# A change to a kernel

A Trainium2 kernel in Tile for eight cores. Each change is traced through the code before it is run; then its result is given, and at the end why.

## The inputs

From the reference program:

~~~python
kernel_name = 'mk_early_fusion_d1_tok_img768_r4_d3c0bb'
~~~

The reference program's inputs, by name, type and shape, before any split over the cores:

~~~text
x: bfloat16 [16, 3, 224, 224]
txt: bfloat16 [16, 128, 192]
L0_tok_W: bfloat16 [192, 768]
L0_tok_b: bfloat16 [192]
L0_tok_class_token: bfloat16 [192]
L0_tok_pos_emb: bfloat16 [197, 192]
L0_attn_sc_token: bfloat16 [1, 196, 192]
L0_attn_W_qkv: bfloat16 [192, 576]
L0_attn_W_proj: bfloat16 [192, 192]
L0_attn_b_proj: bfloat16 [192]
L0_ffn_gate_w: bfloat16 [8, 192]
L0_ffn_w1: bfloat16 [8, 192, 768]
L0_ffn_b1: bfloat16 [8, 768]
L0_ffn_w2: bfloat16 [8, 768, 192]
L0_ffn_b2: bfloat16 [8, 192]
~~~

## The kernel

This version passes the check below.

~~~python
from contextlib import ExitStack
import concourse.bass as bass
from concourse import mybir
from concourse.masks import make_identity, make_upper_triangular
BF = mybir.dt.bfloat16
F32 = mybir.dt.float32
I32 = mybir.dt.int32
AF = mybir.ActivationFunctionType
OP = mybir.AluOpType
AX = mybir.AxisListType
D, H, DH, E, HID = 192, 12, 16, 8, 768
NT = (99, 98, 128)
OFF = (226, 0, 98)
NQ, NK = 325, 521
QT = ((0, 128), (128, 128), (256, 69))
KT = ((0, 128), (128, 128), (256, 128), (384, 128), (512, 9))
def input_shard_spec():
    return {
        "x": (("core_a", "core_b", "hbm"), None, None, None),
        "txt": (("core_a", "core_b", "hbm"), None, None),
    }
def kernel(tc, ins, outs):
    nc = tc.nc
    out = outs[0][:]
    ins = {n: v[:] for n, v in ins.items()}
    with tc.sbuf_pool(name="const", bufs=1) as cp:
        k = load_inputs(tc, nc, ins, cp)
        mine = cp.tile([128, 6, D], BF, name="mine")
        good = fast(tc, nc, k, mine, cp)
        n_good = nc.values_load(good, min_val=0, max_val=128)
        with tc.If(n_good < 128):
            slow(tc, nc, k, mine)
        every = cp.tile([128, 8, 6 * D], BF, name="every")
        with tc.collective(replica_groups=[list(range(8))], shared_outs=[every[:]], sems=1) as cc:
            (recv,) = cc.sems
            cc.remote_dma_broadcast_einops(every[:], mine[:].rearrange("p a d -> p (a d)"), remote_sem=recv,
                                           repeat="R p f -> S p R f")
            cc.wait_inc(recv, 16, acquire=[every[:]])
        ov = out.rearrange("(r s) n d -> n r s d", s=2)
        ev = every[:].rearrange("p r (s t d) -> p r s t d", s=2, t=3)
        for s in range(2):
            nc.sync.dma_start(out=ov[1:99, :, s, :], in_=ev[0:98, :, s, 0, :])
            nc.scalar.dma_start(out=ov[0:1, :, s, :], in_=ev[98:99, :, s, 0, :])
            nc.scalar.dma_start(out=ov[99:197, :, s, :], in_=ev[0:98, :, s, 1, :])
            nc.sync.dma_start(out=ov[197:325, :, s, :], in_=ev[0:128, :, s, 2, :])
class K:
    pass
def row(v):
    return v.rearrange("(o d) -> o d", o=1)
def load_inputs(tc, nc, ins, cp):
    k = K()
    k.ins = ins
    x = ins["x"]
    k.x = [cp.tile([96, 14, 224], BF, name="x_sb%d" % b) for b in range(2)]
    def load_x(b, hh, eng):
        for c in range(3):
            src = x[b, c].rearrange("(g q) w -> q g w", q=16)
            eng.dma_start(out=k.x[b][32 * c + hh:32 * c + 32:2, :, 0:216], in_=src[:, :, 8 * hh:8 * hh + 216])
    k.w = cp.tile([96, 2, 768], BF, name="w_sb")
    nc.scalar.dma_start(out=k.w[:], in_=ins["L0_tok_W"].rearrange("(a p) f -> p a f", p=96))
    load_x(0, 0, nc.sync)
    load_x(0, 1, nc.scalar)
    k.txt = cp.tile([128, 2, D], BF, name="txt")
    nc.sync.dma_start(out=k.txt[:], in_=ins["txt"].rearrange("b n d -> n b d"))
    k.ident = cp.tile([128, 128], BF, name="ident")
    make_identity(nc, k.ident[:])
    k.pos = cp.tile([128, 2, D], BF, name="pos")
    pe = ins["L0_tok_pos_emb"]
    nc.gpsimd.dma_start(out=k.pos[0:98, 0, :], in_=pe[1:99, :])
    nc.gpsimd.dma_start(out=k.pos[98:99, 0, :], in_=pe[0:1, :])
    nc.gpsimd.dma_start(out=k.pos[0:98, 1, :], in_=pe[99:197, :])
    k.sc = cp.tile([98, 2, D], BF, name="sc")
    nc.scalar.dma_start(out=k.sc[:], in_=ins["L0_attn_sc_token"][0].rearrange("(a p) d -> p a d", p=98))
    wq = ins["L0_attn_W_qkv"].rearrange("(a p) f -> p a f", p=96)
    k.wqk = cp.tile([96, 2, 4, 128], BF, name="wqk")
    nc.vector.memset(k.wqk[:, :, :, 96:128], 0.0)
    k.wv = cp.tile([96, 2, D], BF, name="wv")
    for a in range(2):
        nc.sync.dma_start(out=k.wqk[:, a, :, 0:96], in_=wq[:, a, 0:2 * D].rearrange("p (i f) -> p i f", f=96))
    nc.sync.dma_start(out=k.wv[:], in_=wq[:, :, 2 * D:3 * D])
    k.bmov = cp.tile([96, D], BF, name="bmov")
    nc.vector.memset(k.bmov[:], 0.0)
    nc.scalar.dma_start(out=k.bmov[0:1, :], in_=row(ins["L0_tok_b"]))
    nc.scalar.dma_start(out=k.bmov[1:2, :], in_=row(ins["L0_tok_class_token"]))
    k.gw = cp.tile([8, D], BF, name="gw")
    nc.scalar.dma_start(out=k.gw[:], in_=ins["L0_ffn_gate_w"])
    load_x(1, 0, nc.sync)
    load_x(1, 1, nc.sync)
    k.wp = cp.tile([97, 2, D], BF, name="wp")
    nc.sync.dma_start(out=k.wp[0:96, :, :], in_=ins["L0_attn_W_proj"].rearrange("(a p) f -> p a f", p=96))
    nc.sync.dma_start(out=k.wp[96:97, 1, :], in_=row(ins["L0_attn_b_proj"]))
    k.w1 = cp.tile([97, E, 2, HID], BF, name="w1")
    k.w2 = cp.tile([128, E, 6, D], BF, name="w2")
    k.b2 = cp.tile([128, D], BF, name="b2")
    nc.vector.memset(k.b2[:], 0.0)
    nc.sync.dma_start(out=k.b2[0:8, :], in_=ins["L0_ffn_b2"])
    nc.sync.dma_start(out=k.w1[96:97, :, 1, :], in_=ins["L0_ffn_b1"].flatten().rearrange("(o e f) -> o e f", o=1, e=E))
    for e in range(0, E, 4):
        nc.sync.dma_start(out=k.w1[0:96, e:e + 4, :, :],
                          in_=ins["L0_ffn_w1"][e:e + 4].rearrange("e (a p) f -> p e a f", p=96))
        nc.sync.dma_start(out=k.w2[:, e:e + 4, :, :],
                          in_=ins["L0_ffn_w2"][e:e + 4].rearrange("e (a p) f -> p e a f", p=128))
    return k
def constants(tc, nc, k, cp):
    k.bst = cp.tile([96, 99], BF, name="bst")
    nc.vector.memset(k.bst[:], 0.0)
    nc.vector.memset(k.bst[0:2, 98:99], 1.0)
    nc.vector.memset(k.bst[0:1, 0:98], 1.0)
    nc.vector.memset(k.bst[0:1, 98:99], 0.0)
    k.hm = cp.tile([128, 6], F32, name="hm")
    nc.vector.reduce_sum(k.hm[:], k.ident[:, 0:96].rearrange("p (j d) -> p j d", d=16), axis=AX.X)
    k.bm = cp.tile([108, H], F32, name="bm")
    nc.vector.reduce_sum(k.bm[:], k.ident[0:108, 0:108].rearrange("p (j d) -> p j d", d=9), axis=AX.X)
    k.h0 = cp.tile([128, 6, D], F32, name="h0")
    k.h1 = cp.tile([128, 6, D], F32, name="h1")
    k.tri = cp.tile([128, 128], BF, name="tri")
    k.ones = cp.tile([128, 128], BF, name="ones")
    k.iota = cp.tile([128, 128], BF, name="iota")
    k.io = cp.tile([128, 128], F32, name="io")
    k.rec = cp.tile([128, 2, 2, 3, 6], F32, name="rec")
    k.pm = cp.tile([128, 2, 3, E], F32, name="pm")
def late_constants(nc, k, mine):
    make_upper_triangular(nc, k.tri[:])
    nc.gpsimd.memset(k.ones[:], 1.0)
    nc.gpsimd.iota(k.io[:], pattern=[[1, 128]], base=1, channel_multiplier=0, allow_small_or_imprecise_dtypes=True)
    nc.gpsimd.tensor_copy(k.iota[:], k.io[:])
    nc.gpsimd.memset(k.rec[:], 1.0)
    nc.gpsimd.memset(k.pm[:], 0.0)
    nc.gpsimd.memset(mine[:], 0.0)
def fast(tc, nc, k, mine, cp):
    nc.scalar.preload_act_table_set("natural_log_exp_and_others")
    constants(tc, nc, k, cp)
    with tc.sbuf_pool(name="f_one", bufs=1) as p1, tc.sbuf_pool(name="f_two", bufs=2) as p2, \
            tc.sbuf_pool(name="f_many", bufs=4) as pn, \
            tc.psum_pool(name="f_big", bufs=2) as pb, tc.psum_pool(name="f_acc", bufs=1) as pa, \
            tc.psum_pool(name="f_m", bufs=3) as pm, ExitStack() as ctx:
        f = K()
        f.p1, f.p2, f.pn, f.pb, f.pa, f.pm = p1, p2, pn, pb, pa, pm
        ctx.enter_context(tc.manual_schedule(engines={mybir.EngineType.PE, mybir.EngineType.Activation}))
        buffers(nc, f)
        weights_T(nc, k, f, cp)
        for s in range(2):
            nc.gpsimd.tensor_copy(k.h0[:, s * 3 + 2, :], k.txt[:, s, :])
        for _ in embed(nc, k, f, 0):
            pass
        shared_T(nc, k, f)
        pre = qkv(nc, k, f, 0)
        next(pre)
        shared_keys(nc, k, f)
        for _ in pre:
            pass
        late_constants(nc, k, mine)
        late_buffers(nc, f)
        side = Side()
        for s, i in attention(nc, k, f):
            if (s, i) == (0, 1):
                side.start(embed(nc, k, f, 1), qkv(nc, k, f, 1))
            elif (s, i) == (0, 21):
                side.drain()
            elif (s, i) == (1, 1):
                side.start(post(nc, k, f, 0))
            side.step()
        side.drain()
        side.start(post(nc, k, f, 1))
        for _ in experts(nc, k, f, 0, mine):
            side.step()
        side.drain()
        for _ in experts(nc, k, f, 1, mine):
            pass
        ok = p1.tile([128, 72 + 48], F32, name="ok")
        o1 = p1.tile([128, 72], F32, name="o1")
        rec = k.rec[:].rearrange("p a b c d -> p (a b c d)")
        nc.vector.tensor_scalar(o1[:], rec, 1e-30, None, OP.is_ge)
        nc.vector.scalar_tensor_tensor(ok[:, 0:72], rec, 1e20, o1[:], OP.is_le, OP.mult)
        nc.vector.tensor_scalar(ok[:, 72:120], k.pm[:].rearrange("p a b c -> p (a b c)"), 128.5, None, OP.is_le)
        okp = p1.tile([128, 1], F32, name="okp")
        nc.vector.tensor_reduce(okp[:], ok[:], axis=AX.X, op=OP.min)
        okb = p1.tile([128, 1], BF, name="okb")
        nc.vector.tensor_copy(okb[:], okp[:])
        pg = pm.tile([128, 512], F32, name="m")
        nc.tensor.matmul(pg[:, 0:1], k.ones[:], okb[:], start=True, stop=True)
        good = cp.tile([1, 1], I32, name="good")
        nc.vector.tensor_copy(good[:], pg[0:1, 0:1])
    return good[:]
class Side:
    def __init__(self):
        self.stages, self.wait = [], 0
    def start(self, *stages):
        self.stages, self.wait = list(stages), 0
    def step(self):
        while self.stages and self.wait <= 0:
            self.wait = next(self.stages[0], None)
            if self.wait is None:
                self.stages.pop(0)
                self.wait = 0
        self.wait -= 1
    def drain(self):
        for st in self.stages:
            for _ in st:
                pass
        self.stages = []
def buffers(nc, f):
    p1 = f.p1
    f.kT = [p1.tile([128, 2, NK + 7], BF, name="kT%d" % s) for s in range(2)]
    f.qm = [p1.tile([128, H, NQ + 3], BF, name="qm%d" % s) for s in range(2)]
    f.q = [p1.tile([128, 2, NQ + 3], BF, name="q%d" % s) for s in range(2)]
    f.va = [p1.tile([128, 3, H, 17], BF, name="va%d" % s) for s in range(2)]
    f.oT = [p1.tile([97, 2, NQ], BF, name="oT%d" % s) for s in range(2)]
    f.xn2 = [p1.tile([128, 3, D + 2], BF, name="xn2%d" % s) for s in range(2)]
    f.g = [p1.tile([128, 3, 128], BF, name="g%d" % s) for s in range(2)]
    f.lg = [p1.tile([128, 3, E], F32, name="lg%d" % s) for s in range(2)]
    f.o = [p1.tile([128, 3, D], BF, name="o%d" % s) for s in range(2)]
    f.kl = p1.tile([128, 2, H, 9], BF, name="kl")
    f.vs = p1.tile([128, H, 17], BF, name="vs")
    nc.vector.memset(f.vs[:, :, 16:17], 1.0)
    nc.vector.memset(f.kl[:], 0.0)
    for s in range(2):
        nc.vector.memset(f.va[s][:, :, :, 16:17], 1.0)
def late_buffers(nc, f):
    for s in range(2):
        nc.gpsimd.memset(f.oT[s][96:97, 1, :], 1.0)
        nc.gpsimd.memset(f.xn2[s][:, :, D:D + 2], 1.0)
        nc.gpsimd.memset(f.g[s][:], 0.0)
        nc.gpsimd.memset(f.lg[s][:], 0.0)
def weights_T(nc, k, f, cp):
    k.wT = cp.tile([96, 8, D], BF, name="wT")
    k.gwT = cp.tile([96, 2, 8], BF, name="gwT")
    k.scT = cp.tile([96, 2, 196], BF, name="scT")
    wv = k.w[:].rearrange("e a (q j) -> e a q j", j=8)
    for j2 in range(2):
        m = f.pm.tile([128, 512], F32, name="m")
        pt = m[:].bitcast(BF)
        for jj in range(4):
            for a in range(2):
                nc.tensor.transpose(pt[0:96, jj * D + a * 96:jj * D + (a + 1) * 96], wv[:, a, :, j2 * 4 + jj], k.ident[0:96, 0:96])
        nc.vector.tensor_copy(k.wT[:, 4 * j2:4 * j2 + 4, :].rearrange("p j d -> p (j d)"), pt[0:96, 0:4 * D])
def shared_T(nc, k, f):
    m = f.pm.tile([128, 512], F32, name="m")
    pc = m[:].bitcast(BF)
    for a in range(2):
        for i in range(2):
            nc.tensor.transpose(pc[0:96, a * 196 + i * 98:a * 196 + (i + 1) * 98], k.sc[:, i, a * 96:(a + 1) * 96], k.ident[0:98, 0:98])
        nc.tensor.transpose(pc[0:96, 400 + a * 8:408 + a * 8], k.gw[:, a * 96:(a + 1) * 96], k.ident[0:8, 0:8])
    nc.vector.tensor_copy(k.scT[:].rearrange("p a d -> p (a d)"), pc[0:96, 0:392])
    nc.vector.tensor_copy(k.gwT[:].rearrange("p a d -> p (a d)"), pc[0:96, 400:416])
def shared_keys(nc, k, f):
    f.vl = f.p1.tile([108, H, 17], BF, name="vl")
    xrep = f.p1.tile([96, 2, H, 9], BF, name="xrep")
    for a in range(2):
        nc.gpsimd.tensor_copy(xrep[:, a, :, :], k.scT[:, a:a + 1, 187:196].broadcast_to([96, H, 9]))
    for c in range(2):
        m = f.pm.tile([128, 512], F32, name="m")
        for a in range(2):
            nc.tensor.matmul(m[:, 0:196], k.wqk[:, a, 2 + c, :], k.scT[:, a, :], start=a == 0, stop=a == 1)
        nc.vector.tensor_copy(f.kT[0][:, c, NQ:NK], m[:, 0:196])
        nc.gpsimd.tensor_copy(f.kT[1][:, c, NQ:NK], f.kT[0][:, c, NQ:NK])
        nc.vector.tensor_mul(f.kl[:, c, 6 * c:6 * c + 6, :], f.kT[0][:, c:c + 1, 512:NK].broadcast_to([128, 6, 9]),
                             k.hm[:].unsqueeze(2).broadcast_to([128, 6, 9]))
    m = f.pm.tile([128, 512], F32, name="m")
    for a in range(2):
        nc.tensor.matmul(m[:, 0:D], k.scT[:, a, 59:187], k.wv[:, a, :], start=a == 0, stop=a == 1)
    nc.vector.tensor_copy(f.vs[:, :, 0:16], m[:, 0:D].rearrange("p (h d) -> p h d", d=16))
    m = f.pm.tile([128, 512], F32, name="m")
    for a in range(2):
        nc.tensor.matmul(m[0:108, 0:D], xrep[:, a, :, :].rearrange("p h j -> p (h j)"), k.wv[:, a, :],
                         start=a == 0, stop=a == 1)
    nc.vector.tensor_mul(f.vl[:, :, 0:16], m[0:108, 0:D].rearrange("p (h d) -> p h d", d=16),
                         k.bm[:].unsqueeze(2).broadcast_to([108, H, 16]))
    nc.vector.tensor_copy(f.vl[:, :, 16:17], k.bm[:].unsqueeze(2))
def embed(nc, k, f, s):
    xv = k.x[s][:].rearrange("p g (w j) -> p (g w) j", j=16)
    for t in range(2):
        m = f.pm.tile([128, 512], F32, name="m")
        n = NT[t]
        nc.tensor.matmul(m[0:n, 0:D], k.bst[:, 0:n], k.bmov[:], start=True, stop=False)
        for j in range(8):
            nc.tensor.matmul(m[0:98, 0:D], xv[:, t * 98:(t + 1) * 98, j], k.wT[:, j, :], start=False, stop=j == 7)
        nc.vector.tensor_add(k.h0[0:n, s * 3 + t, :], m[0:n, 0:D], k.pos[0:n, t, :])
        yield 1
def transposed(nc, k, f, src, dst):
    for a in range(2):
        m = f.pm.tile([128, 512], F32, name="m")
        pt = m[:].bitcast(BF)
        for t in range(3):
            n = NT[t]
            nc.tensor.transpose(pt[0:96, OFF[t]:OFF[t] + n], src[0:n, t, a * 96:(a + 1) * 96], k.ident[0:n, 0:n])
        nc.vector.tensor_copy(dst[0:96, a, 0:NQ], pt[0:96, 0:NQ])
def qkv(nc, k, f, s):
    xn = f.p2.tile([128, 3, D], BF, name="xn")
    layernorm(nc, f.p2, k.h0, s, xn, act=s == 0)
    xT = f.p2.tile([96, 2, 384], BF, name="xT")
    nc.gpsimd.tensor_copy(xT[:, :, NQ:384], k.scT[:, :, 0:59])
    yield 5
    transposed(nc, k, f, xn, xT)
    yield 2
    for c in range(2):
        m = f.pm.tile([128, 512], F32, name="m")
        for a in range(2):
            nc.tensor.matmul(m[:, 0:NQ], k.wqk[:, a, c, :], xT[:, a, 0:NQ], start=a == 0, stop=a == 1)
        if s == 0:
            nc.scalar.copy(f.q[s][:, c, 0:NQ], m[:, 0:NQ])
        else:
            nc.vector.tensor_copy(f.q[s][:, c, 0:NQ], m[:, 0:NQ])
        yield 1
        m = f.pm.tile([128, 512], F32, name="m")
        for a in range(2):
            nc.tensor.matmul(m[:, 0:NQ], k.wqk[:, a, 2 + c, :], xT[:, a, 0:NQ], start=a == 0, stop=a == 1)
        nc.vector.tensor_copy(f.kT[s][:, c, 0:NQ], m[:, 0:NQ])
        for j in range(6):
            nc.vector.tensor_scalar_mul(f.qm[s][:, 6 * c + j, 0:NQ], f.q[s][:, c, 0:NQ], k.hm[:, j:j + 1])
        yield 1
    for i in range(3):
        m = f.pm.tile([128, 512], F32, name="m")
        for a in range(2):
            nc.tensor.matmul(m[:, 0:D], xT[:, a, i * 128:(i + 1) * 128], k.wv[:, a, :], start=a == 0, stop=a == 1)
        nc.vector.tensor_copy(f.va[s][:, i, :, 0:16], m[:, 0:D].rearrange("p (h d) -> p h d", d=16))
        yield 1
def attention(nc, k, f):
    units = []
    for s in range(2):
        units.append((s, None, None, None))
        units += [(s, g, hp, kt) for g in range(2) for hp in range(3) for kt in range(4)]
    probs, acc = {}, [None]
    pl = [f.p2.tile([108, NQ], BF, name="pl") for s in range(2)]
    def scores(unit):
        s, g, hp, kt = unit
        u = f.pb.tile([128, 2, 512], F32, name="u")
        if g is None:
            for c in range(2):
                nc.tensor.matmul(u[0:108, 0, 0:NQ], f.kl[:, c, :, :].rearrange("p h j -> p (h j)"), f.q[s][:, c, 0:NQ],
                                 start=c == 0, stop=c == 1)
            nc.scalar.activation(pl[s][:], u[0:108, 0, 0:NQ], AF.Exp, scale=0.25)
            return
        for hh in range(2):
            nc.tensor.matmul(u[:, hh, 0:NQ], f.kT[s][:, g, kt * 128:(kt + 1) * 128], f.qm[s][:, 6 * g + 2 * hp + hh, 0:NQ],
                             start=True, stop=True)
        e = f.pn.tile([128, 2, NQ], BF, name="e")
        nc.scalar.activation(e[:], u[:, :, 0:NQ], AF.Exp, scale=0.25)
        probs[unit] = e
    def values(unit):
        s, g, hp, kt = unit
        if g is None:
            return
        if (hp, kt) == (0, 0):
            acc[0] = f.pa.tile([128, 3, 6, 17], F32, name="acc")
            for i, (q0, nq) in enumerate(QT):
                nc.tensor.matmul(acc[0][0:nq, i, :, :].rearrange("p h d -> p (h d)"), pl[s][:, q0:q0 + nq],
                                 f.vl[:, 6 * g:6 * g + 6, :].rearrange("p h d -> p (h d)"), start=i == 0, stop=False,
                                 skip_group_check=True)
        e = probs.pop(unit)
        for hh in range(2):
            h = 2 * hp + hh
            vv = f.va[s][:, kt, 6 * g + h, :] if kt < 3 else f.vs[:, 6 * g + h, :]
            for i, (q0, nq) in enumerate(QT):
                nc.tensor.matmul(acc[0][0:nq, i, h, :], e[:, hh, q0:q0 + nq], vv, start=False,
                                 stop=hp == 2 and kt == 3 and hh == 1, skip_group_check=True)
        if (hp, kt) == (2, 3):
            rec = k.rec[:, s, g, :, :]
            ao = f.p2.tile([128, 3, 6, 17], F32, name="ao")
            for i0, i1, n in ((0, 2, 128), (2, 3, 69)):
                nc.vector.tensor_copy(ao[0:n, i0:i1, :, :], acc[0][0:n, i0:i1, :, :])
            for i0, i1, n in ((0, 2, 128), (2, 3, 69)):
                nc.vector.reciprocal(rec[0:n, i0:i1, :], ao[0:n, i0:i1, :, 16])
                for i in range(i0, i1):
                    nc.vector.tensor_mul(f.o[s][0:n, i, 96 * g:96 * g + 96].rearrange("p (h d) -> p h d", d=16),
                                         ao[0:n, i, :, 0:16], rec[0:n, i, :].unsqueeze(2).broadcast_to([n, 6, 16]))
    scores(units[0])
    scores(units[1])
    for i, unit in enumerate(units):
        if i + 2 < len(units):
            scores(units[i + 2])
        values(unit)
        yield divmod(i, 25)
def post(nc, k, f, s):
    oT, xn, g = f.oT[s], f.xn2[s], f.g[s]
    for a in range(2):
        m = f.pm.tile([128, 512], F32, name="m")
        pt = m[:].bitcast(BF)
        for i, (q0, nq) in enumerate(QT):
            nc.tensor.transpose(pt[0:96, q0:q0 + nq], f.o[s][0:nq, i, a * 96:(a + 1) * 96], k.ident[0:nq, 0:nq])
        nc.vector.tensor_copy(oT[0:96, a, :], pt[0:96, 0:NQ])
    yield 2
    for t in range(3):
        i, n = s * 3 + t, NT[t]
        m = f.pm.tile([128, 512], F32, name="m")
        for a in range(2):
            r = 96 + a
            nc.tensor.matmul(m[0:n, 0:D], oT[0:r, a, OFF[t]:OFF[t] + n], k.wp[0:r, a, :], start=a == 0, stop=a == 1)
        nc.vector.tensor_add(k.h1[0:n, i, :], m[0:n, 0:D], k.h0[0:n, i, :])
    layernorm(nc, f.p2, k.h1, s, xn)
    yield 6
    xT = f.p2.tile([96, 2, NQ], BF, name="xT2")
    transposed(nc, k, f, xn, xT)
    yield 2
    pg = f.pm.tile([128, 512], F32, name="m")
    lg = f.lg[s]
    for t in range(3):
        n, c = NT[t], OFF[t]
        for a in range(2):
            nc.tensor.matmul(pg[0:n, t * E:(t + 1) * E], xT[:, a, c:c + n], k.gwT[:, a, :], start=a == 0, stop=a == 1)
        nc.vector.tensor_copy(lg[0:n, t, :], pg[0:n, t * E:(t + 1) * E])
    m8 = f.p2.tile([128, 3, 8], F32, name="m8")
    ex = f.p2.tile([128, 3, E], F32, name="ex")
    mk = f.p2.tile([128, 3, E], BF, name="mk")
    sm = f.p2.tile([128, 2, 3], F32, name="sm")
    for t in range(3):
        nc.vector.max(m8[:, t, :], lg[:, t, :])
    bc = [128, 3, E]
    nc.vector.tensor_tensor(mk[:], lg[:], m8[:, :, 1:2].broadcast_to(bc), OP.is_ge)
    nc.vector.tensor_sub(ex[:], lg[:], m8[:, :, 0:1].broadcast_to(bc))
    yield 2
    pc = f.pm.tile([128, 512], F32, name="m")
    for t in range(3):
        n = NT[t]
        for b in range(t):
            nc.tensor.matmul(pc[0:n, t * E:(t + 1) * E], k.ones[0:NT[b], 0:n], mk[0:NT[b], b, :], start=b == 0, stop=False)
        nc.tensor.matmul(pc[0:n, t * E:(t + 1) * E], k.tri[0:n, 0:n], mk[0:n, t, :], start=t == 0, stop=True)
        nc.vector.tensor_mul(k.pm[0:n, s, t, :], pc[0:n, t * E:(t + 1) * E], mk[0:n, t, :])
    P = f.p2.tile([128, 3, E, 128], BF, name="P")
    for e in range(E):
        for t in range(3):
            n = NT[t]
            nc.vector.tensor_scalar(P[0:n, t, e, :], k.iota[0:n, :], k.pm[0:n, s, t, e:e + 1], None, OP.is_equal)
    yield 3
    f.xs = f.p2.tile([97, 2, E * 128], BF, name="xs")
    for hf in range(2):
        for a in range(2):
            m = f.pm.tile([128, 512], F32, name="m")
            r = 96 + a
            for t in range(3):
                n = NT[t]
                nc.tensor.matmul(m[0:r, :], xn[0:n, t, a * 96:a * 96 + r], P[0:n, t, 4 * hf:4 * hf + 4, :].rearrange("p e c -> p (e c)"),
                                 start=t == 0, stop=t == 2)
            if s:
                nc.scalar.copy(f.xs[0:r, a, hf * 512:(hf + 1) * 512], m[0:r, :])
            else:
                nc.vector.tensor_copy(f.xs[0:r, a, hf * 512:(hf + 1) * 512], m[0:r, :])
            yield 1
    f.PT = f.p2.tile([128, 3, E, 128], BF, name="PT")
    for t in range(3):
        n = NT[t]
        m = f.pm.tile([128, 512], F32, name="m")
        pt = m[:].bitcast(BF).rearrange("p (e c) -> p e c", e=E)
        for e in range(E):
            nc.tensor.transpose(pt[:, e, 0:n], P[0:n, t, e, :], k.ident[0:n, 0:n])
        nc.vector.tensor_copy(f.PT[:, t, :, 0:n], pt[:, :, 0:n])
        yield 1
    nc.scalar.activation(ex[:], ex[:], AF.Exp)
    nc.vector.reduce_sum(sm[:, 0, :], ex[:], axis=AX.X)
    nc.vector.tensor_mul(ex[:], ex[:], mk[:])
    nc.vector.reduce_sum(sm[:, 1, :], ex[:], axis=AX.X)
    nc.vector.scalar_tensor_tensor(sm[:, 0, :], sm[:, 0, :], 1e-9, sm[:, 1, :], OP.mult, OP.add)
    nc.vector.reciprocal(sm[:, 1, :], sm[:, 0, :])
    nc.vector.tensor_mul(g[:, :, 0:E], ex[:], sm[:, 1, :].unsqueeze(2).broadcast_to(bc))
    yield 2
    pw = f.pm.tile([128, 512], F32, name="m")
    for e in range(E):
        for t in range(3):
            n = NT[t]
            nc.tensor.matmul(pw[:, e:e + 1], P[0:n, t, e, :], g[0:n, t, e:e + 1], start=t == 0, stop=t == 2)
    f.ws = f.p2.tile([128, E], F32, name="ws")
    nc.vector.tensor_copy(f.ws[:], pw[:, 0:E])
    f.gT = f.p2.tile([128, NQ], BF, name="gT")
    m = f.pm.tile([128, 512], F32, name="m")
    pt = m[:].bitcast(BF)
    for t in range(3):
        n = NT[t]
        nc.tensor.transpose(pt[:, OFF[t]:OFF[t] + n], g[0:n, t, :], k.ident[0:n, 0:n])
    nc.vector.tensor_copy(f.gT[:], pt[:, 0:NQ])
def experts(nc, k, f, s, mine):
    xs, PT, ws, gT = f.xs, f.PT, f.ws, f.gT
    Y = f.p2.tile([128, E, D], BF, name="Y")
    hid = {}
    def first(e):
        u = f.pb.tile([128, 2, 512], F32, name="u")
        for c in range(6):
            for a in range(2):
                r = 96 + a
                nc.tensor.matmul(u[:, c // 3, (c % 3) * 128:(c % 3) * 128 + 128], k.w1[0:r, e, a, c * 128:(c + 1) * 128],
                                 xs[0:r, a, e * 128:(e + 1) * 128], start=a == 0, stop=a == 1)
        hid[e] = f.p2.tile([128, 2, 384], BF, name="hT")
        nc.scalar.activation(hid[e][:], u[:, :, 0:384], AF.Gelu)
    first(0)
    for e in range(E):
        if e + 1 < E:
            first(e + 1)
        yield 1
        hT = hid.pop(e)
        m = f.pm.tile([128, 512], F32, name="m")
        for c in range(6):
            nc.tensor.matmul(m[:, 0:D], hT[:, c // 3, (c % 3) * 128:(c % 3) * 128 + 128], k.w2[:, e, c, :], start=c == 0, stop=c == 5)
        nc.vector.tensor_scalar_mul(Y[:, e, :], m[:, 0:D], ws[:, e:e + 1])
        yield 1
    for t in range(3):
        i, n = s * 3 + t, NT[t]
        m = f.pm.tile([128, 512], F32, name="m")
        nc.tensor.matmul(m[0:n, 0:D], gT[:, OFF[t]:OFF[t] + n], k.b2[:], start=True, stop=False)
        for e in range(E):
            nc.tensor.matmul(m[0:n, 0:D], PT[:, t, e, 0:n], Y[:, e, :], start=False, stop=e == E - 1)
        nc.vector.tensor_add(mine[0:n, i, :], m[0:n, 0:D], k.h1[0:n, i, :])
        yield 1
def layernorm(nc, pool, h, s, xn, act=False):
    mv = pool.tile([128, 3, 2], F32, name="mv")
    nc.vector.memset(mv[:], 1.0)
    for t in range(3):
        st = pool.tile([128, 6], F32, name="st")
        n = NT[t]
        nc.vector.bn_stats(st[0:n, :], h[0:n, 3 * s + t, :])
        nc.vector.bn_aggr(mv[0:n, t, :], st[0:n, :])
    v = pool.tile([128, 3], F32, name="v_eps")
    y = pool.tile([128, 3], F32, name="rs")
    w = pool.tile([128, 3], F32, name="nw")
    nc.vector.tensor_scalar_add(v[:], mv[:, :, 1], 1e-5)
    if act:
        nc.scalar.activation(w[:], v[:], AF.Ln)
        nc.scalar.activation(y[:], w[:], AF.Exp, scale=-0.5)
    else:
        rsqrt(nc, v, y, w)
    for t in range(3):
        n = NT[t]
        nc.vector.tensor_scalar(xn[0:n, t, 0:D], h[0:n, 3 * s + t, :], mv[0:n, t, 0:1], y[0:n, t:t + 1],
                                OP.subtract, OP.mult)
def rsqrt(nc, v, y, w):
    nc.vector.tensor_scalar(w[:].bitcast(I32), v[:].bitcast(I32), 1, None, OP.logical_shift_right)
    nc.vector.tensor_scalar(y[:].bitcast(I32), w[:].bitcast(I32), -1, 0x5f3759df, OP.mult, OP.add)
    for _ in range(3):
        nc.vector.scalar_tensor_tensor(w[:], v[:], -0.5, y[:], OP.mult, OP.mult)
        nc.vector.tensor_mul(w[:], w[:], y[:])
        nc.vector.scalar_tensor_tensor(y[:], w[:], 1.5, y[:], OP.add, OP.mult)
def slow(tc, nc, k, mine):
    with tc.sbuf_pool(name="sl_big", bufs=1) as bp, tc.sbuf_pool(name="sl_work", bufs=2) as wp, \
            tc.psum_pool(name="sl_ps", bufs=1) as ps, tc.psum_pool(name="sl_ps2", bufs=2) as ps2:
        wqk = bp.tile([96, 2, 2, H, 32], BF, name="wqk")
        nc.gpsimd.memset(wqk[:], 0.0)
        for i in range(2):
            for a in range(2):
                for c in range(2):
                    nc.gpsimd.tensor_copy(wqk[:, a, i, 6 * c:6 * c + 6, 0:16],
                                          k.wqk[:, a, 2 * i + c, 0:96].rearrange("p (h d) -> p h d", d=16))
        h1 = bp.tile([128, 6, D], F32, name="h1")
        xn2T = bp.tile([97, 2, 2 * NQ], BF, name="xn2T")
        nc.vector.memset(xn2T[96:97, 1, :], 1.0)
        gate = bp.tile([128, 6, E], F32, name="gate")
        for s in range(2):
            slow_attn(tc, nc, k, s, wqk, h1, xn2T, gate, bp, wp, ps, ps2)
        gb = bp.tile([128, 6, E], BF, name="gb")
        gT = bp.tile([8, 2 * NQ], BF, name="gT")
        acc = bp.tile([128, 6, D], F32, name="acc")
        for i in range(6):
            n, c = NT[i % 3], (i // 3) * NQ + OFF[i % 3]
            nc.vector.tensor_copy(gb[0:n, i, :], gate[0:n, i, :])
            pt = ps2.tile([8, 128], BF, name="pf")
            nc.tensor.transpose(pt[:, 0:n], gb[0:n, i, :], k.ident[0:n, 0:n])
            nc.vector.tensor_copy(gT[:, c:c + n], pt[:, 0:n])
            py = ps2.tile([128, D], F32, name="py")
            nc.tensor.matmul(py[0:n, :], gT[:, c:c + n], k.b2[0:8, :], start=True, stop=True)
            nc.vector.tensor_add(h1[0:n, i, :], py[0:n, :], h1[0:n, i, :])
        for e in range(E):
            hT = wp.tile([128, 6, 2 * NQ], BF, name="hT")
            for f in range(6):
                for s in range(2):
                    pf = ps2.tile([128, NQ], F32, name="pf")
                    for a in range(2):
                        r = 96 + a
                        nc.tensor.matmul(pf[:], k.w1[0:r, e, a, f * 128:(f + 1) * 128],
                                         xn2T[0:r, a, s * NQ:(s + 1) * NQ], start=a == 0, stop=a == 1)
                    nc.scalar.activation(hT[:, f, s * NQ:(s + 1) * NQ], pf[:], AF.Gelu)
            for s in range(2):
                for t in range(3):
                    i, n = s * 3 + t, NT[t]
                    py = ps2.tile([128, D], F32, name="py")
                    c = s * NQ + OFF[t]
                    for f in range(6):
                        nc.tensor.matmul(py[0:n, :], hT[:, f, c:c + n], k.w2[:, e, f, :], start=f == 0, stop=f == 5)
                    prev = h1 if e == 0 else acc
                    nc.vector.scalar_tensor_tensor(acc[0:n, i, :], py[0:n, :], gate[0:n, i, e:e + 1],
                                                   prev[0:n, i, :], OP.mult, OP.add)
        for s in range(2):
            for t in range(3):
                i, n = s * 3 + t, NT[t]
                nc.vector.tensor_copy(mine[0:n, i, :], acc[0:n, i, :])
def slow_attn(tc, nc, k, s, wqk, h1, xn2T, gate, bp, wp, ps, ps2):
    xn = wp.tile([128, 3, D], BF, name="xn")
    layernorm(nc, wp, k.h0, s, xn)
    xT = wp.tile([96, 2, NK], BF, name="xT")
    for a in range(2):
        pt = ps2.tile([96, NQ], BF, name="pf")
        for t in range(3):
            n = NT[t]
            nc.tensor.transpose(pt[:, OFF[t]:OFF[t] + n], xn[0:n, t, a * 96:(a + 1) * 96], k.ident[0:n, 0:n])
        nc.vector.tensor_copy(xT[:, a, 0:NQ], pt[:])
    nc.vector.tensor_copy(xT[:, :, NQ:NK], k.scT[:])
    qT = wp.tile([128, 3, NQ], BF, name="qT")
    kT = wp.tile([128, 3, NK], BF, name="kT")
    for g in range(3):
        pq = ps2.tile([128, NQ], F32, name="pf")
        for a in range(2):
            nc.tensor.matmul(pq[:], wqk[:, a, 0, 4 * g:4 * g + 4, :].rearrange("p h d -> p (h d)"), xT[:, a, 0:NQ], start=a == 0, stop=a == 1)
        nc.vector.tensor_copy(qT[:, g, :], pq[:])
        for c0, c1 in ((0, 512), (512, NK)):
            pk = ps2.tile([128, c1 - c0], F32, name="pf")
            for a in range(2):
                nc.tensor.matmul(pk[:], wqk[:, a, 1, 4 * g:4 * g + 4, :].rearrange("p h d -> p (h d)"), xT[:, a, c0:c1], start=a == 0, stop=a == 1)
            nc.vector.tensor_copy(kT[:, g, c0:c1], pk[:])
    v = wp.tile([128, 5, D], BF, name="v")
    for i, (c, n) in enumerate(KT):
        pv = ps2.tile([128, D], F32, name="py")
        for a in range(2):
            nc.tensor.matmul(pv[0:n, :], xT[:, a, c:c + n], k.wv[:, a, :], start=a == 0, stop=a == 1)
        nc.vector.tensor_copy(v[0:n, i, :], pv[0:n, :])
    oT = wp.tile([97, 2, NQ], BF, name="oT")
    nc.vector.memset(oT[96:97, 1, :], 1.0)
    for q0, nq in QT:
        o = wp.tile([128, D], BF, name="o")
        for h in range(H):
            g, j = divmod(h, 4)
            p = slice(32 * j, 32 * j + 32)
            sc = ps.tile([128, 1024], F32, name="sc")
            for c0, c1 in ((0, 512), (512, NK)):
                nc.tensor.matmul(sc[0:nq, c0:c1], qT[p, g, q0:q0 + nq], kT[p, g, c0:c1], start=True, stop=True)
            mx = wp.tile([128, 4], F32, name="mx")
            nc.vector.reduce_max(mx[0:nq, 0:1], sc[0:nq, 0:NK], axis=AX.X)
            nc.vector.tensor_scalar_mul(mx[0:nq, 1:2], mx[0:nq, 0:1], -0.25)
            pr = wp.tile([128, NK], BF, name="pr")
            nc.scalar.activation(pr[0:nq, :], sc[0:nq, 0:NK], AF.Exp, bias=mx[0:nq, 1:2], scale=0.25,
                                 accum_out=mx[0:nq, 2:3])
            nc.vector.reciprocal(mx[0:nq, 3:4], mx[0:nq, 2:3])
            pp = ps.tile([128, 5, 128], BF, name="pp")
            pT = wp.tile([128, 5, 128], BF, name="pT")
            for i, (c, n) in enumerate(KT):
                nc.tensor.transpose(pp[0:n, i, 0:nq], pr[0:nq, c:c + n], k.ident[0:nq, 0:nq])
            nc.vector.tensor_copy(pT[:, 0:4, 0:nq], pp[:, 0:4, 0:nq])
            nc.vector.tensor_copy(pT[0:9, 4, 0:nq], pp[0:9, 4, 0:nq])
            po = ps2.tile([128, D], F32, name="py")
            for i, (c, n) in enumerate(KT):
                nc.tensor.matmul(po[0:nq, 0:16], pT[0:n, i, 0:nq], v[0:n, i, 16 * h:16 * h + 16], start=i == 0, stop=i == 4)
            nc.vector.tensor_scalar_mul(o[0:nq, 16 * h:16 * h + 16], po[0:nq, 0:16], mx[0:nq, 3:4])
        for a in range(2):
            pt = ps2.tile([96, 128], BF, name="pf")
            nc.tensor.transpose(pt[:, 0:nq], o[0:nq, a * 96:(a + 1) * 96], k.ident[0:nq, 0:nq])
            nc.vector.tensor_copy(oT[0:96, a, q0:q0 + nq], pt[:, 0:nq])
    for t in range(3):
        i, n = s * 3 + t, NT[t]
        pp2 = ps2.tile([128, D], F32, name="py")
        for a in range(2):
            r = 96 + a
            nc.tensor.matmul(pp2[0:n, :], oT[0:r, a, OFF[t]:OFF[t] + n], k.wp[0:r, a, :], start=a == 0, stop=a == 1)
        nc.vector.tensor_add(h1[0:n, i, :], pp2[0:n, :], k.h0[0:n, i, :])
    xn2 = wp.tile([128, 3, D], BF, name="xn2")
    layernorm(nc, wp, h1, s, xn2)
    for a in range(2):
        pt = ps2.tile([96, NQ], BF, name="pf")
        for t in range(3):
            n = NT[t]
            nc.tensor.transpose(pt[:, OFF[t]:OFF[t] + n], xn2[0:n, t, a * 96:(a + 1) * 96], k.ident[0:n, 0:n])
        nc.vector.tensor_copy(xn2T[0:96, a, s * NQ:(s + 1) * NQ], pt[:])
    for t in range(3):
        n = NT[t]
        pg = ps2.tile([128, E], F32, name="py")
        c = s * NQ + OFF[t]
        for a in range(2):
            nc.tensor.matmul(pg[0:n, :], xn2T[0:96, a, c:c + n], k.gwT[:, a, :], start=a == 0, stop=a == 1)
        gating(nc, wp, pg, n, gate[:, s * 3 + t, :])
def gating(nc, wp, pg, n, g):
    lg = wp.tile([128, E], F32, name="lg")
    m8 = wp.tile([128, 8], F32, name="m8")
    ex = wp.tile([128, E], F32, name="ex")
    mk = wp.tile([128, E], F32, name="mk")
    sm = wp.tile([128, 4], F32, name="sm")
    nc.vector.tensor_copy(lg[0:n, :], pg[0:n, :])
    nc.vector.max(m8[0:n, :], lg[0:n, :])
    nc.vector.tensor_scalar(ex[0:n, :], lg[0:n, :], m8[0:n, 0:1], None, OP.subtract)
    nc.scalar.activation(ex[0:n, :], ex[0:n, :], AF.Exp, accum_out=sm[0:n, 0:1])
    nc.vector.tensor_scalar(mk[0:n, :], lg[0:n, :], m8[0:n, 1:2], None, OP.is_ge)
    nc.vector.tensor_mul(ex[0:n, :], ex[0:n, :], mk[0:n, :])
    nc.vector.reduce_sum(sm[0:n, 1:2], ex[0:n, :], axis=AX.X)
    nc.vector.scalar_tensor_tensor(sm[0:n, 2:3], sm[0:n, 0:1], 1e-9, sm[0:n, 1:2], OP.mult, OP.add)
    nc.vector.reciprocal(sm[0:n, 3:4], sm[0:n, 2:3])
    nc.vector.tensor_scalar_mul(g[0:n, :], ex[0:n, :], sm[0:n, 3:4])
~~~

## The check

Each version is built for the chip and then run in the instruction-level simulator with its race detector on. The run must end, and the outputs must be finite and agree with the reference within bounds. A version can fail by a data race, a semaphore race, a deadlock, NaN or inf, wrong values, a read of memory that it has not written, or a refusal by the build. The simulator fills memory that was never written with NaN and refuses most reads of bytes that still belong to an earlier tile. Tile gives a tile its slot at its first write; tiles of one tag take their slots in the order in which the code first writes them, while other ready work may be reordered; a deadlock over slots is found when the kernel is built.

## Change 1, to the kernel above

~~~diff
--- before.py
+++ after.py
@@ -137,6 +137,7 @@
         f = K()
         f.p1, f.p2, f.pn, f.pb, f.pa, f.pm = p1, p2, pn, pb, pa, pm
         ctx.enter_context(tc.manual_schedule(engines={mybir.EngineType.PE, mybir.EngineType.Activation}))
+        warm_up(nc, f, 8)
         buffers(nc, f)
         weights_T(nc, k, f, cp)
         for s in range(2):
@@ -152,7 +153,7 @@
         late_constants(nc, k, mine)
         late_buffers(nc, f)
         side = Side()
-        for s, i in attention(nc, k, f):
+        for s, i in attention(tc, nc, k, f):
             if (s, i) == (0, 1):
                 side.start(embed(nc, k, f, 1), qkv(nc, k, f, 1))
             elif (s, i) == (0, 21):
@@ -162,7 +163,7 @@
             side.step()
         side.drain()
         side.start(post(nc, k, f, 1))
-        for _ in experts(nc, k, f, 0, mine):
+        for _ in experts(nc, k, f, 0, mine, late=lambda: gates(nc, f, 1)):
             side.step()
         side.drain()
         for _ in experts(nc, k, f, 1, mine):
@@ -216,6 +217,12 @@
     nc.vector.memset(f.kl[:], 0.0)
     for s in range(2):
         nc.vector.memset(f.va[s][:, :, :, 16:17], 1.0)
+def warm_up(nc, f, n):
+    z = f.p1.tile([128, 512], BF, name="zero")
+    nc.vector.memset(z[:], 0.0)
+    m = f.pm.tile([128, 512], F32, name="m")
+    for _ in range(n):
+        nc.tensor.matmul(m[:], z[:, 0:128], z[:], start=True, stop=True)
 def late_buffers(nc, f):
     for s in range(2):
         nc.gpsimd.memset(f.oT[s][96:97, 1, :], 1.0)
@@ -272,9 +279,10 @@
     for t in range(2):
         m = f.pm.tile([128, 512], F32, name="m")
         n = NT[t]
-        nc.tensor.matmul(m[0:n, 0:D], k.bst[:, 0:n], k.bmov[:], start=True, stop=False)
         for j in range(8):
-            nc.tensor.matmul(m[0:98, 0:D], xv[:, t * 98:(t + 1) * 98, j], k.wT[:, j, :], start=False, stop=j == 7)
+            nc.tensor.matmul(m[0:98, 0:D], xv[:, t * 98:(t + 1) * 98, j], k.wT[:, j, :], start=j == 0, stop=False,
+                             skip_group_check=True)
+        nc.tensor.matmul(m[0:n, 0:D], k.bst[:, 0:n], k.bmov[:], start=False, stop=True, skip_group_check=True)
         nc.vector.tensor_add(k.h0[0:n, s * 3 + t, :], m[0:n, 0:D], k.pos[0:n, t, :])
         yield 1
 def transposed(nc, k, f, src, dst):
@@ -315,7 +323,7 @@
             nc.tensor.matmul(m[:, 0:D], xT[:, a, i * 128:(i + 1) * 128], k.wv[:, a, :], start=a == 0, stop=a == 1)
         nc.vector.tensor_copy(f.va[s][:, i, :, 0:16], m[:, 0:D].rearrange("p (h d) -> p h d", d=16))
         yield 1
-def attention(nc, k, f):
+def attention(tc, nc, k, f):
     units = []
     for s in range(2):
         units.append((s, None, None, None))
@@ -355,15 +363,16 @@
                 nc.tensor.matmul(acc[0][0:nq, i, h, :], e[:, hh, q0:q0 + nq], vv, start=False,
                                  stop=hp == 2 and kt == 3 and hh == 1, skip_group_check=True)
         if (hp, kt) == (2, 3):
-            rec = k.rec[:, s, g, :, :]
-            ao = f.p2.tile([128, 3, 6, 17], F32, name="ao")
-            for i0, i1, n in ((0, 2, 128), (2, 3, 69)):
-                nc.vector.tensor_copy(ao[0:n, i0:i1, :, :], acc[0][0:n, i0:i1, :, :])
-            for i0, i1, n in ((0, 2, 128), (2, 3, 69)):
-                nc.vector.reciprocal(rec[0:n, i0:i1, :], ao[0:n, i0:i1, :, 16])
-                for i in range(i0, i1):
-                    nc.vector.tensor_mul(f.o[s][0:n, i, 96 * g:96 * g + 96].rearrange("p (h d) -> p h d", d=16),
-                                         ao[0:n, i, :, 0:16], rec[0:n, i, :].unsqueeze(2).broadcast_to([n, 6, 16]))
+            with tc.high_priority():
+                rec = k.rec[:, s, g, :, :]
+                ao = f.p2.tile([128, 3, 6, 17], F32, name="ao")
+                for i0, i1, n in ((0, 2, 128), (2, 3, 69)):
+                    nc.vector.tensor_copy(ao[0:n, i0:i1, :, :], acc[0][0:n, i0:i1, :, :])
+                for i0, i1, n in ((0, 2, 128), (2, 3, 69)):
+                    nc.vector.reciprocal(rec[0:n, i0:i1, :], ao[0:n, i0:i1, :, 16])
+                    for i in range(i0, i1):
+                        nc.vector.tensor_mul(f.o[s][0:n, i, 96 * g:96 * g + 96].rearrange("p (h d) -> p h d", d=16),
+                                             ao[0:n, i, :, 0:16], rec[0:n, i, :].unsqueeze(2).broadcast_to([n, 6, 16]))
     scores(units[0])
     scores(units[1])
     for i, unit in enumerate(units):
@@ -388,7 +397,7 @@
             nc.tensor.matmul(m[0:n, 0:D], oT[0:r, a, OFF[t]:OFF[t] + n], k.wp[0:r, a, :], start=a == 0, stop=a == 1)
         nc.vector.tensor_add(k.h1[0:n, i, :], m[0:n, 0:D], k.h0[0:n, i, :])
     layernorm(nc, f.p2, k.h1, s, xn)
-    yield 6
+    yield 7
     xT = f.p2.tile([96, 2, NQ], BF, name="xT2")
     transposed(nc, k, f, xn, xT)
     yield 2
@@ -398,29 +407,34 @@
         n, c = NT[t], OFF[t]
         for a in range(2):
             nc.tensor.matmul(pg[0:n, t * E:(t + 1) * E], xT[:, a, c:c + n], k.gwT[:, a, :], start=a == 0, stop=a == 1)
+    for t in range(3):
+        n = NT[t]
         nc.vector.tensor_copy(lg[0:n, t, :], pg[0:n, t * E:(t + 1) * E])
-    m8 = f.p2.tile([128, 3, 8], F32, name="m8")
-    ex = f.p2.tile([128, 3, E], F32, name="ex")
-    mk = f.p2.tile([128, 3, E], BF, name="mk")
-    sm = f.p2.tile([128, 2, 3], F32, name="sm")
+    f.m8 = m8 = f.p2.tile([128, 3, 8], F32, name="m8")
+    f.mk = mk = f.p2.tile([128, 3, E], BF, name="mk")
     for t in range(3):
         nc.vector.max(m8[:, t, :], lg[:, t, :])
-    bc = [128, 3, E]
-    nc.vector.tensor_tensor(mk[:], lg[:], m8[:, :, 1:2].broadcast_to(bc), OP.is_ge)
-    nc.vector.tensor_sub(ex[:], lg[:], m8[:, :, 0:1].broadcast_to(bc))
-    yield 2
+    nc.vector.tensor_tensor(mk[:], lg[:], m8[:, :, 1:2].broadcast_to([128, 3, E]), OP.is_ge)
+    if s == 0:
+        gates(nc, f, s)
+    yield 3
     pc = f.pm.tile([128, 512], F32, name="m")
     for t in range(3):
         n = NT[t]
         for b in range(t):
             nc.tensor.matmul(pc[0:n, t * E:(t + 1) * E], k.ones[0:NT[b], 0:n], mk[0:NT[b], b, :], start=b == 0, stop=False)
         nc.tensor.matmul(pc[0:n, t * E:(t + 1) * E], k.tri[0:n, 0:n], mk[0:n, t, :], start=t == 0, stop=True)
+    pmb = f.p2.tile([128, 3, E], BF, name="pmb")
+    for t in range(3):
+        n = NT[t]
         nc.vector.tensor_mul(k.pm[0:n, s, t, :], pc[0:n, t * E:(t + 1) * E], mk[0:n, t, :])
-    P = f.p2.tile([128, 3, E, 128], BF, name="P")
-    for e in range(E):
+    nc.vector.tensor_copy(pmb[:], k.pm[:, s, :, :])
+    f.P = P = f.p2.tile([128, 3, E, 128], BF, name="P")
+    for hf in range(2):
         for t in range(3):
             n = NT[t]
-            nc.vector.tensor_scalar(P[0:n, t, e, :], k.iota[0:n, :], k.pm[0:n, s, t, e:e + 1], None, OP.is_equal)
+            nc.vector.tensor_tensor(P[0:n, t, 4 * hf:4 * hf + 4, :], k.iota[0:n, :].unsqueeze(1).broadcast_to([n, 4, 128]),
+                                    pmb[0:n, t, 4 * hf:4 * hf + 4].unsqueeze(2).broadcast_to([n, 4, 128]), OP.is_equal)
     yield 3
     f.xs = f.p2.tile([97, 2, E * 128], BF, name="xs")
     for hf in range(2):
@@ -431,28 +445,28 @@
                 n = NT[t]
                 nc.tensor.matmul(m[0:r, :], xn[0:n, t, a * 96:a * 96 + r], P[0:n, t, 4 * hf:4 * hf + 4, :].rearrange("p e c -> p (e c)"),
                                  start=t == 0, stop=t == 2)
-            if s:
+            if s and a:
                 nc.scalar.copy(f.xs[0:r, a, hf * 512:(hf + 1) * 512], m[0:r, :])
             else:
                 nc.vector.tensor_copy(f.xs[0:r, a, hf * 512:(hf + 1) * 512], m[0:r, :])
             yield 1
-    f.PT = f.p2.tile([128, 3, E, 128], BF, name="PT")
-    for t in range(3):
-        n = NT[t]
-        m = f.pm.tile([128, 512], F32, name="m")
-        pt = m[:].bitcast(BF).rearrange("p (e c) -> p e c", e=E)
-        for e in range(E):
-            nc.tensor.transpose(pt[:, e, 0:n], P[0:n, t, e, :], k.ident[0:n, 0:n])
-        nc.vector.tensor_copy(f.PT[:, t, :, 0:n], pt[:, :, 0:n])
-        yield 1
+    if s == 0:
+        slot_weights(nc, k, f, s)
+def gates(nc, f, s):
+    lg, m8, mk = f.lg[s], f.m8, f.mk
+    bc = [128, 3, E]
+    ex = f.p2.tile([128, 3, E], F32, name="ex")
+    sm = f.p2.tile([128, 2, 3], F32, name="sm")
+    nc.vector.tensor_sub(ex[:], lg[:], m8[:, :, 0:1].broadcast_to(bc))
     nc.scalar.activation(ex[:], ex[:], AF.Exp)
     nc.vector.reduce_sum(sm[:, 0, :], ex[:], axis=AX.X)
     nc.vector.tensor_mul(ex[:], ex[:], mk[:])
     nc.vector.reduce_sum(sm[:, 1, :], ex[:], axis=AX.X)
     nc.vector.scalar_tensor_tensor(sm[:, 0, :], sm[:, 0, :], 1e-9, sm[:, 1, :], OP.mult, OP.add)
     nc.vector.reciprocal(sm[:, 1, :], sm[:, 0, :])
-    nc.vector.tensor_mul(g[:, :, 0:E], ex[:], sm[:, 1, :].unsqueeze(2).broadcast_to(bc))
-    yield 2
+    nc.vector.tensor_mul(f.g[s][:, :, 0:E], ex[:], sm[:, 1, :].unsqueeze(2).broadcast_to(bc))
+def slot_weights(nc, k, f, s):
+    g, P = f.g[s], f.P
     pw = f.pm.tile([128, 512], F32, name="m")
     for e in range(E):
         for t in range(3):
@@ -467,8 +481,9 @@
         n = NT[t]
         nc.tensor.transpose(pt[:, OFF[t]:OFF[t] + n], g[0:n, t, :], k.ident[0:n, 0:n])
     nc.vector.tensor_copy(f.gT[:], pt[:, 0:NQ])
-def experts(nc, k, f, s, mine):
-    xs, PT, ws, gT = f.xs, f.PT, f.ws, f.gT
+def experts(nc, k, f, s, mine, late=None):
+    xs, P = f.xs, f.P
+    PT = f.p2.tile([128, 3, E, 128], BF, name="PT")
     Y = f.p2.tile([128, E, D], BF, name="Y")
     hid = {}
     def first(e):
@@ -484,7 +499,23 @@
     for e in range(E):
         if e + 1 < E:
             first(e + 1)
+        if s and e == 0:
+            slot_weights(nc, k, f, s)
         yield 1
+        if s == 0 and e == 6:
+            late()
+        if e == 0:
+            ws, gT = f.ws, f.gT
+        if 2 <= e < 5:
+            t, n = e - 2, NT[e - 2]
+            m = f.pm.tile([128, 512], F32, name="m")
+            pt = m[:].bitcast(BF).rearrange("p (e c) -> p e c", e=E)
+            for x in range(E):
+                nc.tensor.transpose(pt[:, x, 0:n], P[0:n, t, x, :], k.ident[0:n, 0:n])
+            if s:
+                nc.vector.tensor_copy(PT[:, t, :, 0:n], pt[:, :, 0:n])
+            else:
+                nc.scalar.copy(PT[:, t, :, 0:n], pt[:, :, 0:n])
         hT = hid.pop(e)
         m = f.pm.tile([128, 512], F32, name="m")
         for c in range(6):
@@ -523,7 +554,7 @@
 def rsqrt(nc, v, y, w):
     nc.vector.tensor_scalar(w[:].bitcast(I32), v[:].bitcast(I32), 1, None, OP.logical_shift_right)
     nc.vector.tensor_scalar(y[:].bitcast(I32), w[:].bitcast(I32), -1, 0x5f3759df, OP.mult, OP.add)
-    for _ in range(3):
+    for _ in range(2):
         nc.vector.scalar_tensor_tensor(w[:], v[:], -0.5, y[:], OP.mult, OP.mult)
         nc.vector.tensor_mul(w[:], w[:], y[:])
         nc.vector.scalar_tensor_tensor(y[:], w[:], 1.5, y[:], OP.add, OP.mult)
~~~

### Trace

1. Hunks in order.
 - `warm_up(nc, f, 8)`: new p1 tile `zero` (1024 B), one `m` PSUM tile, eight matmuls.
 - `attention(tc, ...)`: new argument; the accumulator evacuation goes under `tc.high_priority()`.
 - `experts(..., late=...)`: a callback to `gates(nc, f, 1)`.
 - `embed`: the bias matmul moves from first to last; the start flag moves to `j == 0`.
 - `post`: waits 6→7 and 2→3; copies split into own loops; `m8`, `mk`, `P` stored on `f`; new `pmb`; `P` built by `tensor_tensor`; `s and a` chooses the xs copy engine; PT transposes leave.
 - `gates` and `slot_weights` are split out. `experts` takes the PT transposes at e = 2, 3, 4 and the gate work for s = 1.
 - `rsqrt`: two iterations instead of three.

2. Warm-up. `z` is fully memset before `z[:, 0:128]` and `z[:]` are read. Each output is 512 fp32, exactly one bank, with `start=True`, so the repeats overwrite. Nothing reads `m`, so its slot is free after the eighth matmul. PSUM: pb 2×2 banks, pa 1, pm 3, total 8, unchanged.

3. Space. The const pool is about 101,900 B: w1 24,576, w2 18,432, `every` 18,432, x 12,544, h0 and h1 9,216, the rest smaller. p1 is about 37,700 B with `zero`; two slots of p2 are about 56,000 B with `pmb`; pn is about 5,200 B. The sum is near 200,800 B against about 208 KiB usable. It fits with about 12 KiB to spare.

4. Embed, t = 0, n = 99. The first trip is `m[0:98, 0:D]`, `start=j == 0`; trips j = 1..7 add to rows 0..97; last comes `m[0:n, 0:D], k.bst[:, 0:n], ... start=False`. Row 98, the class token, is named only by that last matmul. Does it overwrite or add? By the Trainium skill's page "PSUM — Partial Sum Buffer", a starting matmul clears bits in every quadrant it writes: 98 rows round to 128, so row 98's bit is cleared. If bits are then set per element, the bias matmul finds row 98 clear and overwrites, and the class token is right; rows 0..97 add, also right.

5. The same page warns that on trn2 the set is per quadrant and column, so row 98 would count as written after j = 0 and take stale data. For s = 0, if the three slots rotate, warm-up takes slot 0, the two `weights_T` tiles take 1 and 2, and t = 0 returns to slot 0, whose row 98 is zero: harmless either way. For s = 1 the slot last held data from qkv or other work, so a per-quadrant rule would shift that class token. The printed text does not say at which partition granularity the simulator sets written bits. This remains the open risk. For t = 1, n = 98 and no extra row exists.

6. Is `f.mk` the s = 1 version when `late()` runs? Count side steps in experts(0), two yields per e. Step 1 runs post(1) to `yield 2`; step 3 reaches `yield 7`; step 10 reaches the `yield 2` after `transposed`; step 12 runs logits, `m8`, `mk` and reaches `yield 3`. At e = 6 the code after the first yield runs after step 13. So `f.m8`, `f.mk` and `lg[1]` belong to s = 1 and are written. The margin is one step, but it is fixed by Python order.

7. Captures in experts. For s = 0 `xs, P = f.xs, f.P` run at the generator's first advance, before the first side step; post(1) replaces `f.P` at step 15 and `f.xs` at step 18. The s = 0 values survive. `ws, gT = f.ws, f.gT` run at e = 0 after step 1; post(0) called `slot_weights` and was drained. For s = 1 `slot_weights` runs before the yield at e = 0, so the same lines pick up the new tiles. `f.g[1]` was filled by `late()` in experts(0).

8. Slots. P, xs, PT, ws, gT, m8, mk, ex, sm and pmb are each allocated once per sample: two tiles in two slots, so none waits for reuse. `hT` keeps its rotation: `first(e+1)` needs the slot of e−1, whose second-layer matmuls are earlier on PE.

9. PE and ACT in code order. At e = 2 for s = 0, ACT has gelu(3), then the PT copy; PE has the first layer of 3, the transposes, then the second layer of 2. The copy needs transposes already earlier on PE, and gelu(4) needs a pb slot released by gelu(2). No cycle. The gates Exp at e = 6 needs only the Vector subtraction, fed by logits matmuls issued around step 12. The `m` tiles are short: each is evacuated by work that needs no later PE instruction.

10. PT contents. The loop at e = 2, 3, 4 gives t = 0, 1, 2, all before the final `PT[:, t, e, 0:n]` reads, which touch only columns 0..n−1. `pt` holds 8×128 bf16 = 2 KiB, one bank. ACT reads PSUM in bf16 and writes SBUF, which the skill permits.

11. `pmb`. `k.pm` is zeroed in full by `late_constants`, then rows 0..n−1 are written, so the full copy reads written bytes. Positions up to 325 become bf16: integers to 256 are exact and larger ones stay at or above 256, so none matches iota 1..128. The `tensor_tensor` has both inputs in SBUF from partition 0, shape [n, 4, 128] on both sides and on the output; hf = 0, 1 cover all eight experts.

12. High priority changes only choice among ready Vector work. The `ao` copies depend on the last `acc` matmul and the next `acc` tile on those copies; the data edges stay. `rsqrt` with two Newton steps from the magic seed leaves about 5e-6 relative error, far under bf16 rounding.

13. Weighing. No race, cycle, missing write or illegal operand turned up. The riskiest access is row 98 in `embed`, closed by the quadrant-wide clear of `start=j == 0` if bits are set per element; with per-quadrant setting the s = 1 class token would come out as wrong finite values. The forecast is a pass, with wrong values as the main alternative.

Verdict before the run: it passes the check (chance of passing: 60 in 100).

### Result

The version read memory that it had not written, or went out of bounds.

~~~text
concourse.bass_interp.WorkerFailure: Worker process crashed during simulation: 1 (exit code 1), 2 (exit code 1), 3 (exit code 1), 4 (exit code 1), 5 (exit code 1), 6 (exit code 1), 7 (exit code 1), 8 (exit code 1)
Worker 1 raised RuntimeError: Attempt to read data for psum tensor m_250 (id: 4) accessed memory that's potentially conflicting with
- m_192 (line 223, id: 1)
(The other workers' errors are in this exception's `raised`, and on stderr.)
~~~

## Trying a fix

The message refuses a read in m_250 (id 4) of bytes still held by m_192 (id 1, line 223), the tile of warm_up. Counting f.pm tiles: warm_up takes id 1, weights_T likely ids 2 and 3, so id 4 is embed's t = 0 tile, back in the first of three slots. Its j matmuls write rows 0..97 only; the bias matmul, now last with start=False, names rows 0..98. As in step 5, the first product marks row 98's quadrant as written, so the bias adds onto row 98, last written by warm_up. Zero contents do not excuse that read. The moved bias line set this off. A repair must write all n rows with start=True before any add; a zero matmul does so without waiting for bmov. Sample 1 shares this line.

~~~diff
--- before.py
+++ after.py
@@ -219,5 +219,5 @@
         nc.vector.memset(f.va[s][:, :, :, 16:17], 1.0)
 def warm_up(nc, f, n):
-    z = f.p1.tile([128, 512], BF, name="zero")
+    f.zero = z = f.p1.tile([128, 512], BF, name="zero")
     nc.vector.memset(z[:], 0.0)
     m = f.pm.tile([128, 512], F32, name="m")
@@ -280,8 +280,8 @@
         m = f.pm.tile([128, 512], F32, name="m")
         n = NT[t]
+        nc.tensor.matmul(m[0:n, 0:D], f.zero[0:96, 0:n], f.zero[0:96, 0:D], start=True, stop=False)
         for j in range(8):
-            nc.tensor.matmul(m[0:98, 0:D], xv[:, t * 98:(t + 1) * 98, j], k.wT[:, j, :], start=j == 0, stop=False,
-                             skip_group_check=True)
-        nc.tensor.matmul(m[0:n, 0:D], k.bst[:, 0:n], k.bmov[:], start=False, stop=True, skip_group_check=True)
+            nc.tensor.matmul(m[0:98, 0:D], xv[:, t * 98:(t + 1) * 98, j], k.wT[:, j, :], start=False, stop=False)
+        nc.tensor.matmul(m[0:n, 0:D], k.bst[:, 0:n], k.bmov[:], start=False, stop=True)
         nc.vector.tensor_add(k.h0[0:n, s * 3 + t, :], m[0:n, 0:D], k.pos[0:n, t, :])
         yield 1
~~~

The zero matmul writes rows 0..n-1 of m in its own tile, so every later add meets written bytes and row 98 ends as the class token alone. The zero tile is filled before use and adds no space. The group now starts and stops on the same n rows, so skip_group_check is dropped; a complaint there is a small new risk. A second fault may hide in the moved gates or transposes, but none shows in the code. Chance of passing: 87 in 100.

The patched version passed the check.

The run confirms that the refused read is gone and that nothing it hid fails the check; the patched version was not run on a chip. The patch cures the fault: all n rows are written before any add, and the bias stays last. It adds one matmul per `embed` tile, four in all, of which the two at t = 1 are not needed. The try's "must write all n rows with start=True" is too strict: by the PSUM page a VectorE memset of `m` to zero before the group would also leave row 98 with the right sum (not run). No other place to mend shows. Dropping `skip_group_check` was not tested alone.

## Why change 1 failed

The deciding rule is on the Trainium skill's page "PSUM — Partial Sum Buffer": on trn2 a matmul with `first_mm` clears the written bits over whole 32-partition quadrants, any matmul sets them for its columns over whole quadrants, and on the inactive partitions of a written quadrant the data stays untouched, so a later matmul without `first_mm` accumulates onto stale data. The original kernel was protected by its order: the 99-row bias matmul came first with `start=True`.

By that page a chip's result would be wrong too (not run): for s = 0 the stale row is warm-up's zeros and adds nothing, but for s = 1 the slot holds other work, likely nonzero, and the class token would then be wrong.

The trace in hindsight. Step 4 found the place, and step 5 named the right rule but left it as "the open risk"; step 13 then closed it "if bits are set per element". That condition is the opposite of what the PSUM page reports as measured on trn2. Step 5's remark that the text does not give the granularity concerned only the simulator; the page's rule should have been the working one.

Step 5 also called s = 0 "harmless either way" because warm-up leaves zeros. The check refuses most reads of bytes that still belong to an earlier tile, this add's among them, whatever their value, and step 5's own slot count had already paired the two tiles. Its alternative outcome, wrong values for s = 1, would come later than this refusal, so the ranking in step 13 was wrong as well. Step 13's statement that no missing write turned up was false too: no matmul with `start=True` in that tile covered row 98, which is what the patched version supplies.

To carry over. When a change reorders an accumulation group, check that the matmul with `start=True` covers every row that later ones name. Rows beyond it in the same 32-partition quadrant get their written bit set on trn2, so a later add reads the slot's earlier contents.
